# A change to a kernel

A Trainium2 kernel in raw Bass. Each change is traced through the code before it is run; then its result is given, and at the end why.

## The inputs

From the reference program:

~~~python
kernel_name = 'mk_xattn_seq_d4_seqx_r4_3fb1d8'
~~~

The reference program's inputs, by name, type and shape:

~~~text
x: float32 [16, 100, 512]
ctx_2048: float32 [16, 361, 512]
mask_Bx1xSxS2_ff0: float32 [16, 1, 100, 361]
mask_BxS2_bf1: bool [16, 361]
L0_xattn_Wq: float32 [512, 512]
L0_xattn_bq: float32 [512]
L0_xattn_Wk: float32 [512, 128]
L0_xattn_bk: float32 [128]
L0_xattn_Wv: float32 [512, 128]
L0_xattn_bv: float32 [128]
L0_xattn_Wo: float32 [512, 512]
L0_xattn_bo: float32 [512]
L0_xattn_gamma: float32 [512]
L0_xattn_beta: float32 [512]
L1_xattn_ln1_w: float32 [512]
L1_xattn_ln1_b: float32 [512]
L1_xattn_ln2_w: float32 [512]
L1_xattn_ln2_b: float32 [512]
L1_xattn_maa_x: float32 [512]
L1_xattn_maa_w1: float32 [512, 160]
L1_xattn_maa_w2: float32 [5, 32, 512]
L1_xattn_maa_stack: float32 [1, 5, 512]
L1_xattn_time_decay: float32 [512]
L1_xattn_td_w1: float32 [512, 64]
L1_xattn_td_w2: float32 [64, 512]
L1_xattn_u: float32 [32, 16, 1]
L1_xattn_Wr: float32 [512, 512]
L1_xattn_Wk: float32 [512, 512]
L1_xattn_Wv: float32 [512, 512]
L1_xattn_Wg: float32 [512, 512]
L1_xattn_Wo: float32 [512, 512]
L1_xattn_gn_w: float32 [512]
L1_xattn_gn_b: float32 [512]
L1_xattn_ffn_maa_k: float32 [512]
L1_xattn_ffn_maa_r: float32 [512]
L1_xattn_Wfk: float32 [512, 512]
L1_xattn_Wfr: float32 [512, 512]
L1_xattn_Wfv: float32 [512, 512]
L2_xattn_ln1_w: float32 [512]
L2_xattn_ln1_b: float32 [512]
L2_xattn_q_w: float32 [512, 512]
L2_xattn_q_b: float32 [512]
L2_xattn_k_w: float32 [512, 512]
L2_xattn_k_b: float32 [512]
L2_xattn_v_w: float32 [512, 512]
L2_xattn_v_b: float32 [512]
L2_xattn_cproj_w: float32 [512, 512]
L2_xattn_cproj_b: float32 [512]
L2_xattn_ln2_w: float32 [512]
L2_xattn_ln2_b: float32 [512]
L2_xattn_fc_w: float32 [512, 2048]
L2_xattn_fc_b: float32 [2048]
L2_xattn_proj_w: float32 [2048, 512]
L2_xattn_proj_b: float32 [512]
L3_xattn_ln1_w: float32 [512]
L3_xattn_ln1_b: float32 [512]
L3_xattn_ln2_w: float32 [512]
L3_xattn_ln2_b: float32 [512]
L3_xattn_maa_x: float32 [512]
L3_xattn_maa_w1: float32 [512, 160]
L3_xattn_maa_w2: float32 [5, 32, 512]
L3_xattn_maa_stack: float32 [1, 5, 512]
L3_xattn_time_decay: float32 [512]
L3_xattn_td_w1: float32 [512, 64]
L3_xattn_td_w2: float32 [64, 512]
L3_xattn_u: float32 [32, 16, 1]
L3_xattn_Wr: float32 [512, 512]
L3_xattn_Wk: float32 [512, 512]
L3_xattn_Wv: float32 [512, 512]
L3_xattn_Wg: float32 [512, 512]
L3_xattn_Wo: float32 [512, 512]
L3_xattn_gn_w: float32 [512]
L3_xattn_gn_b: float32 [512]
L3_xattn_ffn_maa_k: float32 [512]
L3_xattn_ffn_maa_r: float32 [512]
L3_xattn_Wfk: float32 [512, 512]
L3_xattn_Wfr: float32 [512, 512]
L3_xattn_Wfv: float32 [512, 512]
~~~

## The kernel

This version passes the check below. Parts that the changes do not touch are left out, as marked.

~~~python
from contextlib import ExitStack
import numpy as np
import concourse.bass as bass
from concourse import mybir
F32 = mybir.dt.float32
F32R = mybir.dt.float32r
MASK = mybir.dt.from_np(np.dtype(bool))
ALU = mybir.AluOpType
ACT = mybir.ActivationFunctionType
B, L, S, D = 16, 100, 361, 512
P = 128
C = D // P
T = B * L
NB = 2
N = NB * L
G = B // NB
# ... lines 17 to 19 left out
DM, DD = 32, 64
F = 2048
SC = [(0, 128), (128, 128), (256, S - 256)]
FLT = float(np.finfo(np.float32).max)
ARENA = 53200
# ... lines 25 to 27 left out
        self.sem, self.per = sem, per
    def at(self, i, n=0):
        return i * self.per + n + 1
def ds(i, n):
    return bass.ds(i * n, n)
class Region:
    def __init__(self, arena, start):
        self.arena, self.at = arena, start
    def take(self, *shape):
        n = int(np.prod(shape))
        v = self.arena[:, self.at:self.at + n]
# ... lines 39 to 47 left out
class Core:
    def __init__(self, nc, ctx, dram):
        self.nc, self.ctx, self.dram, self.signals = nc, ctx, dram, []
        self.arena = ctx.enter_context(nc.sbuf_tensor("arena", [P, ARENA], F32))
        r = Region(self.arena, 0)
# ... lines 53 to 59 left out
        self.epsc = r.take(2)
        self.st = r.take(C, 2, B)
        self.own = r.at
# ... lines 63 to 69 stand in the diff
    def new_signal(self, name, per=1):
        self.signals.append(Signal(self.ctx.enter_context(self.nc.semaphore(name)), per))
        return self.signals[-1]
    def part(self, w, m, rows=P):
        return self.psum[0:rows, 2 * w + m // 2, (m % 2) * N:(m % 2) * N + N]
    def load(self, sp, quarters):
        x = self.dram["xT"].rearrange("p (c t) -> p c t", c=C)
        for q in quarters:
            tokens = slice(q * 2 * N, (q + 1) * 2 * N)
            told = self.input_rest if q else self.input_head
            sp.dma_start(self.X[:, :, tokens], x[:, :, tokens]).then_inc(told.sem, 16)
            if q == 1:
# ... lines 82 to 87 stand in the diff
                    sp.wait_ge(*after.early)
                    waited = 1
                if b > after.left and waited < 2:
                    sp.wait_ge(*after.done)
                    waited = 2
            sp.dma_start(self.arena[:, a:b], source(a, b)).then_inc(told(n), 16)
        if after and waited < 2:
# ... lines 95 to 103 stand in the diff
        else:
            eng.wait_ge(self.input_head.sem, self.input_head.at(1))
            eng.wait_ge(self.input_rest.sem, self.input_rest.at(1))
            eng.wait_ge(self.constants.sem, self.constants.at(1))
class Layer:
    def __init__(self, sync, tensor, vector, scalar, gpsimd, done, early, left, pieces):
        self.sync, self.tensor, self.vector, self.scalar, self.gpsimd = sync, tensor, vector, scalar, gpsimd
        self.done, self.early, self.left, self.pieces = done, early, left, pieces
def two(v):
    return v.rearrange("p (a b) n -> p a (b n)", a=2)
def program(nc, dram, out_dram, layers=(0, 1, 2, 3)):
    with ExitStack() as ctx:
        core = Core(nc, ctx, dram)
        shared = RwkvMemory(core)
        stack, after = [], None
        for n in layers:
            if n % 2 == 0:
                stack.append((mha_attention if n else gqa_attention)(core, f"L{n}", after))
            else:
                stack.append(rwkv(core, shared, f"L{n}", 0 if n == 1 else G, after))
            after = stack[-1]
        block = ctx.enter_context(nc.Block())
# ... lines 126 to 132 stand in the diff
            x = out_dram.rearrange("p (c t) -> p c t", c=C)
            with sp.Fori(0, n) as g:
                sp.wait_ge(*done(g))
                sp.dma_start(x[:, :, ds(g, T // n)], core.X[:, :, ds(g, T // n)]).then_inc(core.stored.sem, 16)
# ... lines 137 to 142 stand in the diff
        def _(pe):
            for layer in stack:
                layer.tensor(pe)
# ... lines 146 to 153 left out
def norm_signals(core, name, per=2):
    return [core.new_signal(f"{name}_{n}", per) for n in ("mu", "cen", "sq", "var", "lnv", "rstd", "nrm")]
class Norm:
    def __init__(self, core, told, nth, eps, mean_in, var_in):
        self.core, self.nth, self.eps = core, nth + 1, eps
        self.mean_ps, self.var_ps = (core.bank[b][:, 0:N] for b in (mean_in, var_in))
        self.mu, self.cen, self.sq, self.var, self.lnv, self.rstd, self.nrm = told
    def memory(self, r, rs=None):
        self.yc, self.s2 = r.take(C, N), r.take(C, N)
        self.rs = r.take(N) if rs is None else rs
        return self
    def pe_mean(self, pe, src, i):
        for c in range(C):
            mm = pe.matmul(self.mean_ps, self.core.mean_w, src(c), start=c == 0, stop=c == C - 1)
        mm.then_inc(self.mu.sem, 1)
# ... lines 169 to 175 left out
    def pe_var(self, pe, i):
        pe.wait_ge(self.sq.sem, self.sq.at(i, self.nth))
        for c in range(C):
            mm = pe.matmul(self.var_ps, self.core.mean_w, self.s2[:, c, :], start=c == 0,
                           stop=c == C - 1)
        mm.then_inc(self.var.sem, 1)
    def act_rstd(self, act, i):
        act.wait_ge(self.var.sem, self.var.at(i, self.nth))
        act.activation(self.rs, self.var_ps, ACT.Ln,
                       bias=self.core.epsc[:, self.eps:self.eps + 1]).then_inc(self.lnv.sem, 1)
# ... lines 186 to 193 left out
def project(pe, core, w, weight, src, k_chunks=C, m_chunks=range(C)):
    for m in m_chunks:
        for k in range(k_chunks):
            mm = pe.matmul(core.part(w, m), weight[:, k, m * P:(m + 1) * P], src(k), start=k == 0,
                           stop=k == k_chunks - 1)
    return mm
VEC = ["ln1_w", "ln1_b", "maa_x", "stack0", "stack1", "stack2", "stack3", "stack4", "time_decay", "u", "gn_w",
       "gn_b", "ln2_w", "ln2_b", "ffn_maa_k", "ffn_maa_r", "zero"]
RWKV_SIGNALS = dict(
    weights=16 * 5, weights_back=16 * 4, columns=3, v_out=32,
# ... lines 204 to 211 left out
BACK = DM * 2
class RwkvMemory:
    def __init__(self, core):
        r = Region(core.arena, core.own)
        start = r.at
        self.W = {}
        for n in ("r", "k", "v", "g"):
            self.W[n] = r.take(C, D)
        self.w1 = r.take(C, 5 * DM)
        self.w2 = r.take(D)
        self.low = r.take(D)
# ... lines 223 to 226 left out
        for n in ("o", "fr", "fk", "fv"):
            self.W[n] = r.take(C, D)
        self.start, q = start, C * D
# ... lines 230 to 254 left out
def rwkv(core, m, name, base, after):
# ... lines 256 to 259 left out
    def wait(eng, n, i, k=0):
# ... lines 261 to 267 left out
    def pairs(v, cc):
# ... lines 269 to 280 left out
    def sync(sp):
        n = len(m.front_spans)
        core.load_weights(sp, after, m.front_spans + m.back_spans,
                          lambda a, b: dram[name + "_w"][:, a - m.start:b - m.start],
                          lambda k: sem("weights" if k < n else "weights_back"))
# ... lines 286 to 307 left out
    def turns(eng, body):
        core.wait_before(eng, after)
        wait(eng, "weights", occ + 1)
# ... lines 311 to 319 left out
    def tensor(pe):
        def body(i, g, front, rec, back, tail):
            f, b, t = i + 1, i - 1, i - 2
            def reduce(pair, j):
                wait(pe, "r_states", j, 2 * pair + 2)
                for n in (2 * pair, 2 * pair + 1):
                    cc, q, _, t0 = item(n)
                    rv = m.ring[n % 4].rearrange("p (h c) (b e) -> p h (c b) e", h=2, b=NB)
                    for h in range(2):
                        r0 = 32 * (t0 + h)
                        mm = pe.matmul(psum[r0:r0 + 32, 6, 0:2 * N], core.red_w[:, 24 - 8 * q:56 - 8 * q],
                                       rv[:, h, :, 0:L], start=q == 0, stop=q == 3)
                mm.then_inc(sem("r_states_sum"), 1)
            def project_half(n, src, h, bank, told):
                for j in range(2):
                    for k in range(C):
                        c = 2 * h + j
                        mm = pe.matmul(chunk(bank, j), m.W[n][:, k, c * P:(c + 1) * P], src[:, k, :], start=k == 0,
                                       stop=k == C - 1)
                mm.then_inc(sem(told), 1)
            def heads(weight, src, told):
                for c in range(C):
                    mm = pe.matmul(chunk(4 + c // 2, c % 2), weight, src[:, c, :], start=True, stop=True)
                mm.then_inc(sem(told), 1)
            def mix(x):
                w, th, r0 = (m.w2, m.tha, DM * x) if x < 4 else (m.low, m.thl, BACK)
                for c in range(C):
                    mm = pe.matmul(chunk(4 + c // 2, c % 2), w[r0:r0 + DM, c * P:(c + 1) * P], th[r0:r0 + DM, :],
                                   start=True, stop=True)
                mm.then_inc(sem("mix_sum"), 1)
# ... lines 350 to 411 left out
            if front:
# ... lines 413 to 417 left out
                for k in range(C):
                    mm = pe.matmul(chunk(7, 1, BACK, BACK + DM), m.w1[:, k, P:P + DM], m.xx[:, k, :], start=k == 0,
                                   stop=k == C - 1)
                mm.then_inc(sem("mix_hidden_sum"), 1)
# ... lines 422 to 458 left out
            if front:
                wait(pe, "mixed", f, 2)
                for k in range(C):
                    mm = pe.matmul(chunk(3, 0, 0, DD), m.td1[:, k, :], m.xm[1][:, k, :], start=k == 0, stop=k == C - 1)
                mm.then_inc(sem("decay_hidden_sum"), 1)
# ... lines 464 to 471 left out
            if front:
                wait(pe, "decay_hidden", f, 1)
                wait(pe, "mix_term", f, 16)
                for c in range(C):
                    mm = pe.matmul(chunk(4 + c // 2, c % 2), m.low[0:DD, c * P:(c + 1) * P], m.thl[0:DD, :], start=True,
                                   stop=True)
                mm.then_inc(sem("decay_sum"), 1)
# ... lines 479 to 493 left out
    def vector(dve):
# ... lines 495 to 671 left out
        core.wait_before(dve, after)
        wait(dve, "weights", occ + 1)
# ... lines 674 to 677 left out
    def scalar(act):
        def body(i, g, front, rec, back, tail):
# ... lines 680 to 689 left out
            def decay(j, cc):
                for h in range(2):
                    dst = m.we[:, cc, 2 * h:2 * h + 2].rearrange("p c (b e) -> p (c b) e", b=NB)[:, :, 1:E]
                    act.activation(dst, pairs(m.e1, cc), ACT.Exp, scale=-1.0).then_inc(sem("decay"), 1)
# ... lines 694 to 731 left out
            if back:
# ... lines 733 to 735 left out
                act.activation(two(m.ors), wide[2], ACT.Ln, bias=core.epsc[:, 0:1]).then_inc(sem("head_log_var"), 1)
# ... lines 737 to 794 left out
            if back:
# ... lines 796 to 798 left out
                for c in range(C):
                    act.activation(m.xs2[:, c, :, 1:E], seq(m.n2.yc)[:, c], ACT.Identity, bias=vec("ln2_b", c),
# ... lines 801 to 807 left out
            if front:
                wait(act, "decay_sum", f, 1)
                for c in range(C):
                    act.activation(m.e1[:, c, :], chunk(4 + c // 2, c % 2), ACT.Exp, bias=vec("time_decay", c)).then_inc(
# ... lines 812 to 834 left out
    def gpsimd(pool):
        def body(i, g, front, rec, back, tail):
# ... lines 837 to 840 left out
            for n in range(16):
                if rec:
# ... lines 843 to 845 left out
                    rb = pairs(m.r, n // 8).unsqueeze(1).broadcast_to([P, 2, 2 * NB, L])
# ... lines 847 to 863 left out
def gqa_attention(core, name, after):
    X, part, dram, bank, ident = core.X, core.part, core.dram, core.bank, core.ident
    s = lambda n, per=1: core.new_signal(name + "_" + n, per)
    KV, H, TURNS = P, 64, B // 2
    QUADS = H // 4
    scale = -1.0 / np.sqrt(D // 32)
    parity, one, minus_one = core.hmask[:, 0:2], core.hmask[:, 2:3], core.hmask[:, 3:4]
    r = Region(core.arena, core.own)
    start = r.at
    Wq = r.take(C, D)
    Wk = r.take(C, KV)
    Wv = r.take(C, KV)
    ctxt = [r.take(C, S) for _ in range(2)]
    kT = [r.take(S) for _ in range(2)]
    raw = r.take(S)
    nmask = [r.take(S) for _ in range(2)]
# ... lines 880 to 882 left out
    pT = [r.take(3, 4, 4 * L) for _ in range(2)]
    spread_rden = r.take(4 * L)
    nmx, den, rden, carry = (r.take(H) for _ in range(4))
    rden_rows = r.take(4, 4, 2, 16)
    left = r.at
    Wo = r.take(C, D)
    vec = r.take(26, C)
    bv_rows = r.take(KV)
    w_end = r.at
# ... lines 892 to 894 left out
    s2 = [n.s2.rearrange("p c n -> p (c n)") for n in norms]
    sm = [s2[0][:, 0:S], s2[0][:, S:2 * S], s2[1][:, 0:S], s2[1][:, S:2 * S]]
# ... lines 897 to 903 stand in the diff
    mask_in = s("mask", 32)
    mask_ready, q_masked = s("mask_ready", 2), s("qm", 4)
    k_sum, v_sum, k_ready, v_ready = s("k_sum", 2), s("v_sum", 6), s("k_ready", 2), s("v_ready", 8)
# ... lines 907 to 913 stand in the diff
    pairs = G // 2
    def spans(a, b, n):
        step = -(-(b - a) // n)
        return [(a + k * step, min(b, a + (k + 1) * step)) for k in range(n)]
    def turns(eng, step):
        for q in range(QUADS):
            step(0, q, True, False)
        with eng.Fori(1, TURNS - 1) as t:
            for q in range(QUADS):
                step(t, q, False, False)
        for q in range(QUADS + 6):
            step(TURNS - 1, q, False, True)
    def there(q, first):
# ... lines 927 to 933 stand in the diff
            if not first:
                sp.wait_ge(v_sum.sem, v_sum.at(t, 3 * u - 3))
            sp.dma_start(ctxt[u], dram["ctxT"][bass.ds(b, 1)].rearrange("o p c s -> p (o c) s")).then_inc(
# ... lines 937 to 943 left out
        with sp.Fori(1, TURNS) as t:
            for u in range(2):
                loads(t, sp.snap(2 * t + u), u, False)
# ... lines 947 to 953 stand in the diff
                    pe.wait_ge(q_ready.sem, q_ready.at(t, 4 * u - 4))
                src = lambda k: X[:, k, bass.ds(t * (2 * N) + u * N, N)]
                project(pe, core, 2 + u, Wq, src).then_inc(q_sum.sem, 1)
        if not after:
# ... lines 958 to 966 stand in the diff
                pe.wait_ge(n.sem, n.at(t, 16 * (1 + u // 2)))
                pe.wait_ge(v_ready.sem, v_ready.at(t, 4 * u))
            for k in chunks:
                mm = pe.matmul(bank[6][:, 0:S], Wk[:, k, :], ctxt[u % 2][:, k, :], start=k == 0, stop=k == C - 1)
            if C - 1 in chunks:
                mm.then_inc(k_sum.sem, 1)
        def values(t, u, j, first):
            a, n = SC[j]
            if j == 0:
                pe.wait_ge(k_ready.sem, k_ready.at(t, u + 1))
                if u or not first:
                    pe.wait_ge(rden_spread.sem, rden_spread.at(t, u))
            for k in range(C):
                mm = pe.matmul(bank[6][0:n, j * P:(j + 1) * P], ctxt[u][:, k, a:a + n], Wv[:, k, :], start=k == 0,
                               stop=k == C - 1)
            mm.then_inc(v_sum.sem, 1)
        def spread_reciprocals(t, u, last):
            pe.wait_ge(rden_repeated.sem, rden_repeated.at(t, 2 * u + 2))
            if not (last and u):
                pe.wait_ge(k_ready.sem, k_ready.at(t, u + 2))
            for g in range(4):
                mm = pe.matmul(bank[6][:, g * L:(g + 1) * L], rden_rows[0:L, g].rearrange("l n o d -> l (n o d)"),
                               ident[0:L, 0:L], start=True, stop=True)
# ... lines 990 to 997 stand in the diff
            w = SC[j][1]
            for n in range(4):
                mm = pe.matmul(bank[5][32 * n:32 * n + 32, 0:4 * L], vs[m // 2 % 2][0:w, j, 2 * n + m % 2, :],
                               pT[m % 2][0:w, j, n, :], start=m % 2 == 0 and j == 0, stop=m % 2 == 1 and j == 2)
            if j == 2:
                mm.then_inc(weighted_sum.sem, 1)
        def step(t, q, first, last):
            u, o, g = q // 8, q % 8 // 4, q % 4
            def transposes(pair):
                if not there(q - 1, first):
                    return
                for n in pair:
# ... lines 1010 to 1019 stand in the diff
                    mm.then_inc(probs_transposed.sem, 1)
            if q < QUADS:
                if q % 8 == 0:
                    pe.wait_ge(q_masked.sem, q_masked.at(t, 2 * u + 2))
                    pe.wait_ge(k_ready.sem, k_ready.at(t, u + 1))
                if q or not first:
                    pe.wait_ge(scores_masked.sem, scores_masked.at(t, 4 * q))
                for n in range(4):
                    a = slice(32 * n, 32 * n + 32)
                    pe.matmul(bank[n][0:L, 0:S], qm[u][a, o, g, :], kT[u][a, :], start=True,
# ... lines 1030 to 1037 left out
            if q < QUADS:
# ... lines 1039 to 1042 left out
                if not (last and u):
                    if q % 8 == 4:
                        keys(t, u + 1, (0,))
                    if q % 8 == 5:
                        keys(t, u + 1, (1, 2))
                    if q % 8 == 6:
                        keys(t, u + 1, (3,))
            transposes((2, 3))
# ... lines 1051 to 1056 stand in the diff
            for u in range(2):
                pe.wait_ge(residual_added.sem, residual_added.at(t))
                src = lambda k: qT[:, k, bass.ds(t * (2 * N) + u * N, N)]
# ... lines 1060 to 1072 left out
        with pe.Fori(0, pairs - 1) as t:
            behind_it(t, True)
        behind_it(pairs - 1, False)
    def vector(dve):
        core.wait_before(dve, after)
        dve.wait_ge(weights.sem, weights.at(1))
        for u in range(2):
            dve.memset(vs[u], 0.0).then_inc(zeroed.sem, 1)
        for p in pr:
            dve.memset(p[:, S:3 * P], 0.0).then_inc(zeroed.sem, 1)
        def queries(t):
            for u in range(2):
                dve.wait_ge(q_sum.sem, q_sum.at(t, u + 1))
                for c in range(C):
                    dve.tensor_scalar(qT[:, c, bass.ds(t * (2 * N) + u * N, N)], part(2 + u, c), vec_("bq", c), scale,
                                      ALU.add, ALU.mult).then_inc(q_ready.sem, 1)
        with dve.Fori(0, pairs) as t:
            queries(t)
        def values(t, u):
            dve.wait_ge(v_sum.sem, v_sum.at(t, 3 * u + 3))
            for j0, j1, w in ((0, 2, P), (2, 3, SC[2][1])):
                for odd in range(2):
                    src = bank[6][0:w, j0 * P:j1 * P].rearrange("p (j a o d) -> p j a o d", a=4, o=2, d=16)
                    bias = bv_rows[0:w].rearrange("p (a o d) -> p a o d", a=4, o=2)[:, :, odd]
                    dst = vs[u][0:w, j0:j1].rearrange("p j (a o) d -> p j a o d", o=2)
                    dve.tensor_tensor(dst[:, :, :, odd, 16 * odd:16 * odd + 16], src[:, :, :, odd],
                                      bias.unsqueeze(1).broadcast_to([w, j1 - j0, 4, 16]),
                                      ALU.add).then_inc(v_ready.sem, 1)
        def step(t, q, first, last):
            u = q // 8
            def masked_scores(n):
                if q >= QUADS:
# ... lines 1105 to 1110 left out
                dve.tensor_tensor_reduce(out=sm[n][0:L], in0=bank[n][0:L, 0:S], in1=nmask[u][0:L],
                                         scale=1.0, scalar=FLT, op0=ALU.add, op1=ALU.min,
                                         accum_out=nmx[0:L, k:k + 1]).then_inc(scores_masked.sem, 1)
            def copy(n):
                if not there(q - 1, first):
# ... lines 1116 to 1122 stand in the diff
                                bank[7][:, 0:3 * L].rearrange("p (j l) -> p j l", j=3)).then_inc(copied_by_dve.sem, 1)
            if q < QUADS and q % 8 == 0:
                dve.wait_ge(mask_ready.sem, mask_ready.at(t, u + 1))
# ... lines 1126 to 1131 stand in the diff
                dve.reciprocal(rden[0:L, c:c + 32], den[0:L, c:c + 32]).then_inc(reciprocal_ready.sem, 1)
            masked_scores(3)
            copy(3)
            if q < QUADS and q % 8 == 3:
                values(t, u)
            if q % 8 == 4:
                if there(q - 12, first):
                    dve.wait_ge(weighted_sum.sem, weighted_sum.at(t, 2 * u))
                    dve.wait_ge(rden_spread.sem, rden_spread.at(t, u))
                    dve.tensor_tensor(qT[:, :, bass.ds(t * (2 * L) + (u - 1) * L, L)],
                                      bank[5][:, 0:4 * L].rearrange("p (h l) -> p h l", h=4),
# ... lines 1143 to 1148 left out
        def residual(t):
            for u in range(2):
                dve.wait_ge(out_sum.sem, out_sum.at(t, u + 1))
                x = xo(t, u)
                for c in range(C):
                    dve.scalar_tensor_tensor(x[:, c, :], part(2 + u, c), vec_("bo", c), x[:, c, :], ALU.add,
# ... lines 1155 to 1165 left out
        with dve.Fori(0, pairs - 1) as t:
            behind_it(t, True)
        behind_it(pairs - 1, False)
    def scalar(act):
        core.wait_before(act, after)
        act.wait_ge(weights.sem, weights.at(1))
        def keys(t, u):
            act.wait_ge(k_sum.sem, k_sum.at(t, u + 1))
            act.activation(kT[u % 2], bank[6][:, 0:S], ACT.Identity, bias=vec_("bk", 0)).then_inc(k_ready.sem, 1)
        def step(t, q, first, last):
            u = q // 8
            def exponential(n):
                if q >= QUADS:
                    return
                k = 4 * q + n
# ... lines 1181 to 1183 left out
                act.activation(pr[k % 8][0:L, 0:S], sm[n][0:L], ACT.Exp, bias=nmx[0:L, k:k + 1],
                               scale=-1.0, accum_out=den[0:L, k:k + 1]).then_inc(exp_ready.sem, 1)
            def copy(n):
                if not there(q - 1, first):
                    return
                m = (q - 1) // 4
                act.wait_ge(probs_transposed.sem, probs_transposed.at(t, 4 * (q - 1) + n + 1))
# ... lines 1191 to 1203 stand in the diff
            if q % 8 == 1 and there(q - 8, first):
                act.wait_ge(rden_sum.sem, rden_sum.at(t, u))
                act.wait_ge(attention_ready.sem, attention_ready.at(t, u - 1))
                act.activation(spread_rden, bank[6][:, 0:4 * L], ACT.Copy).then_inc(rden_spread.sem, 1)
            exponential(2)
            exponential(3)
            copy(2)
        keys(0, 0)
        act.wait_ge(zeroed.sem, zeroed.at(1))
        turns(act, step)
        with act.Fori(0, pairs) as t:
            for u in range(2):
                norms[u].act_square(act, t)
            for u in range(2):
                norms[u].act_rstd(act, t)
            for u in range(2):
                norms[u].wait_scaled(act, t)
                for c in range(C):
# ... lines 1222 to 1228 stand in the diff
                                   parity[:, o:o + 1].unsqueeze(2).broadcast_to([P, C, L]),
                                   ALU.mult).then_inc(q_masked.sem, 1)
# ... lines 1231 to 1233 left out
            pool.tensor_tensor(nmask[u][0:L], raw[0:L], minus_one[0:L].broadcast_to([L, S]),
# ... lines 1235 to 1246 left out
        with pool.Fori(1, TURNS) as t:
# ... lines 1248 to 1253 left out
    return Layer(sync, tensor, vector, scalar, gpsimd, (norm_ready.sem, norm_ready.at(pairs)),
                 (attention_ready.sem, attention_ready.at(TURNS)), left,
                 (pairs, lambda t: (norm_ready.sem, norm_ready.at(t, 8))))
def mha_attention(core, name, after):
    X, part, dram, bank, ident = core.X, core.part, core.dram, core.bank, core.ident
    s = lambda n, per=1: core.new_signal(name + "_" + n, per)
    H, TURNS = 32, B // 2
    QUADS = H // 4
    scale = -1.0 / np.sqrt(D // 16)
    r = Region(core.arena, core.own)
    start = r.at
    Wq = r.take(C, D)
    Wk = r.take(C, D)
    Wv = r.take(C, D)
    Wo = r.take(C, D)
    vec = r.take(26, C)
    w_end = r.at
# ... lines 1271 to 1274 left out
    ctxt = [r.take(C, S) for _ in range(2)]
    kT = [r.take(C, S) for _ in range(2)]
    nmask = [r.take(S) for _ in range(2)]
    vs = [r.take(3, D) for _ in range(2)]
    qs = [r.take(C, L) for _ in range(2)]
    pr = [r.take(3 * P) for _ in range(8)]
    pT = [r.take(3, 4, L) for _ in range(2)]
    nmx, den, rden, carry = (r.take(H) for _ in range(4))
    masks = r.take(B * S // 4).bitcast(MASK)
    r2 = Region(core.arena, over)
    fc = r2.take(C, F)
    pj = r2.take(F // P, D)
    hid = [r2.take(F // P, N) for _ in range(2)]
    left = start + 3 * C * D
# ... lines 1289 to 1291 left out
    sm = [s2[0][:, 0:S], s2[0][:, S:2 * S], s2[1][:, 0:S], s2[1][:, S:2 * S]]
    VN = ["ln1_w", "ln1_b", "q_b", "k_b", "v_b", "cproj_b", "ln2_w", "ln2_b", "proj_b"]
    def vec_(n, c):
        return vec[:, VN.index(n), c:c + 1]
    weights = s("weights", 64)
    q_sum, q_ready, q_normed = s("q_sum", 2), s("q_ready", 8), s("q_normed", 8)
    ctx_in, mask_in = [s(f"ctx{u}", 16) for u in range(2)], s("mask", 16)
    mask_ready, q_copied = s("mask_ready", 2), s("q_copied", 2)
    k_sum, v_sum, k_ready, v_ready = s("k_sum", 8), s("v_sum", 6), s("k_ready", 8), s("v_ready", 6)
    zeroed = s("zeroed", 8)
    scores_ready, scores_masked, exp_ready = s("scores", H), s("scores_masked", H), s("exp", H)
    reciprocal_ready, probs_ready, probs_transposed = s("reciprocal", QUADS), s("probs", H), s("probs_transposed", H)
    copied_by_act, copied_by_dve = s("copied_by_act", H // 2), s("copied_by_dve", H // 2)
    weighted_sum, attention_ready = s("weighted_sum", QUADS), s("attention_ready", 2)
# ... lines 1306 to 1308 left out
    pairs = G // 2
# ... lines 1310 to 1312 left out
    def spans(a, b, n):
        step = -(-(b - a) // n)
        return [(a + k * step, min(b, a + (k + 1) * step)) for k in range(n)]
    def turns(eng, step):
        for q in range(QUADS):
            step(0, q, True, False)
        with eng.Fori(1, TURNS - 1) as t:
            for q in range(QUADS):
                step(t, q, False, False)
        for q in range(QUADS + 2):
            step(TURNS - 1, q, False, True)
    def there(q, first):
        return q < QUADS and (q >= 0 or not first)
    def sync(sp):
        core.load_weights(sp, after, spans(start, left, 2) + spans(left, w_end, 2),
                          lambda a, b: dram[name + "_w"][:, a - start:b - start], lambda k: weights.sem)
        every = dram["mask2"].rearrange("b s -> (b s)").unsqueeze(0).broadcast_to([L, B * S])
        sp.dma_start(masks[0:L], every).then_inc(mask_in.sem, 16)
        def loads(t, b, u, first):
            if not first:
                sp.wait_ge(v_sum.sem, v_sum.at(t, 3 * u - 3))
            sp.dma_start(ctxt[u], dram["ctxT"][bass.ds(b, 1)].rearrange("o p c s -> p (o c) s")).then_inc(
# ... lines 1335 to 1346 left out
    def tensor(pe):
        core.wait_before(pe, after)
        pe.wait_ge(weights.sem, weights.at(1))
# ... lines 1350 to 1355 left out
        def queries(t, first):
            for u in range(2):
                if not first:
                    pe.wait_ge(q_ready.sem, q_ready.at(t, 4 * u - 4))
                pe.wait_ge(q_normed.sem, q_normed.at(t, 4 * u + 4))
                project(pe, core, 2 + u, Wq, lambda k: yq[u][:, k, :]).then_inc(q_sum.sem, 1)
# ... lines 1362 to 1368 left out
        pe.wait_ge(q_ready.sem, q_ready.at(pairs))
        def key_part(t, u, c, k):
            if k == 0:
                if c == 0:
                    pe.wait_ge(ctx_in[u % 2].sem, ctx_in[u % 2].at(t, 16 * (1 + u // 2)))
                if c >= 2:
                    pe.wait_ge(k_ready.sem, k_ready.at(t, 4 * u + c - 1))
                else:
                    pe.wait_ge(v_ready.sem, v_ready.at(t, 3 * u - c))
            mm = pe.matmul(bank[6 + c % 2][:, 0:S], Wk[:, k, c * P:(c + 1) * P], ctxt[u % 2][:, k, :],
                           start=k == 0, stop=k == C - 1)
            if k == C - 1:
                mm.then_inc(k_sum.sem, 1)
        def value_part(t, u, j, k):
            a, n = SC[j]
            if k == 0:
                if j < 2:
                    pe.wait_ge(k_ready.sem, k_ready.at(t, 4 * u + 3 + j))
                else:
                    pe.wait_ge(v_ready.sem, v_ready.at(t, 3 * u + 1))
            mm = pe.matmul(bank[6 + j % 2][0:n, :], ctxt[u % 2][:, k, a:a + n], Wv[:, k, :], start=k == 0,
                           stop=k == C - 1)
            if k == C - 1:
                mm.then_inc(v_sum.sem, 1)
        def scores(t, q, first):
# ... lines 1394 to 1396 left out
            pe.wait_ge(k_ready.sem, k_ready.at(t, 4 * u + c + 1))
            if q or not first:
                pe.wait_ge(scores_masked.sem, scores_masked.at(t, 4 * q))
            for n in range(4):
                a = slice(32 * n, 32 * n + 32)
                pe.matmul(bank[n][0:L, 0:S], qs[u][a, c, :], kT[u][a, c, :], start=True, stop=True).then_inc(scores_ready.sem, 1)
        def weighted(t, q):
            u, c = q // 4, q % 4
            pe.wait_ge(copied_by_act.sem, copied_by_act.at(t, 2 * q + 2))
            pe.wait_ge(copied_by_dve.sem, copied_by_dve.at(t, 2 * q + 2))
# ... lines 1407 to 1409 left out
            for j, (a, w) in enumerate(SC):
                for n in range(4):
                    h = 4 * c + n
                    mm = pe.matmul(bank[5][32 * n:32 * n + 32, c * L:(c + 1) * L], vs[u % 2][0:w, j, 32 * h:32 * h + 32],
                                   pT[q % 2][0:w, j, n, :], start=j == 0, stop=j == 2)
            mm.then_inc(weighted_sum.sem, 1)
        def transposes(t, q, n, first):
            h = 4 * q + n
            pe.wait_ge(probs_ready.sem, probs_ready.at(t, h + 1))
            if h or not first:
                if n % 2 == 0:
                    pe.wait_ge(copied_by_dve.sem, copied_by_dve.at(t, h // 2))
                else:
                    pe.wait_ge(copied_by_act.sem, copied_by_act.at(t, h // 2 + 1))
            for j in range(3):
                mm = pe.transpose(bank[4][:, j * L:(j + 1) * L], pr[h % 8][0:L, j * P:(j + 1) * P], ident[0:L, 0:L])
            mm.then_inc(probs_transposed.sem, 1)
# ... lines 1427 to 1452 left out
        def behind_it(t, more):
# ... lines 1454 to 1465 left out
            for q in range(8):
# ... lines 1467 to 1475 left out
                for m in range(4):
                    j = (q % 4) * 4 + m
                    for k in range(C):
                        mm = pe.matmul(part(2 + q % 2, m), fc[:, k, j * P:(j + 1) * P], norms[u].yc[:, k, :],
                                       start=k == 0, stop=k == C - 1)
                mm.then_inc(fc_sum.sem, 1)
# ... lines 1482 to 1489 left out
    def vector(dve):
        core.wait_before(dve, after)
        dve.wait_ge(weights.sem, weights.at(1))
        for p in pr:
            dve.memset(p[:, S:3 * P], 0.0).then_inc(zeroed.sem, 1)
# ... lines 1495 to 1500 left out
        def queries(t):
            for u in range(2):
                dve.wait_ge(q_sum.sem, q_sum.at(t, u + 1))
                for c in range(C):
                    dve.tensor_scalar(qT[:, c, bass.ds(t * (2 * N) + u * N, N)], part(2 + u, c), vec_("q_b", c), scale,
                                      ALU.add, ALU.mult).then_inc(q_ready.sem, 1)
# ... lines 1507 to 1514 left out
        def value_chunk(t, u, j):
            w = SC[j][1]
            dve.wait_ge(v_sum.sem, v_sum.at(t, 3 * u + j + 1))
            dve.tensor_copy(vs[u % 2][0:w, j], bank[6 + j % 2][0:w, :]).then_inc(v_ready.sem, 1)
        def step(t, q, first, last):
            u, more = q // 4, q < QUADS and not (last and q // 4)
            def copy(n):
                if not there(q - 1, first):
                    return
                dve.wait_ge(probs_transposed.sem, probs_transposed.at(t, 4 * (q - 1) + n + 1))
                if n == 1 and (q >= 3 or not first):
                    dve.wait_ge(weighted_sum.sem, weighted_sum.at(t, q - 2))
                dve.tensor_copy(pT[(q - 1) % 2][:, :, n],
                                bank[4][:, 0:3 * L].rearrange("p (j l) -> p j l", j=3)).then_inc(copied_by_dve.sem, 1)
# ... lines 1529 to 1596 left out
    def scalar(act):
        core.wait_before(act, after)
        act.wait_ge(weights.sem, weights.at(1))
        def norm_ahead(t, first):
# ... lines 1601 to 1604 left out
            for u in range(2):
# ... lines 1606 to 1608 left out
                for c in range(C):
                    act.activation(yq[u][:, c, :], norms[u].yc[:, c, :], ACT.Identity, bias=vec_("ln1_b", c),
                                   scale=vec_("ln1_w", c)).then_inc(q_normed.sem, 1)
# ... lines 1612 to 1614 left out
        def keys(t, u, c):
            act.wait_ge(k_sum.sem, k_sum.at(t, 4 * u + c + 1))
            act.activation(kT[u % 2][:, c, :], bank[6 + c % 2][:, 0:S], ACT.Identity,
                           bias=vec_("k_b", c)).then_inc(k_ready.sem, 1)
        def step(t, q, first, last):
            u = q // 4
            def copy(n):
                if not there(q - 1, first):
                    return
                act.wait_ge(probs_transposed.sem, probs_transposed.at(t, 4 * (q - 1) + n + 1))
                if n == 0 and (q >= 3 or not first):
                    act.wait_ge(weighted_sum.sem, weighted_sum.at(t, q - 2))
                act.activation(pT[(q - 1) % 2][:, :, n], bank[4][:, 0:3 * L].rearrange("p (j l) -> p j l", j=3),
                               ACT.Copy).then_inc(copied_by_act.sem, 1)
# ... lines 1629 to 1648 left out
        with act.Fori(0, pairs) as t:
# ... lines 1650 to 1653 left out
            for u in range(2):
                norms[u].wait_scaled(act, t + behind)
                for c in range(C):
                    y = norms[u].yc[:, c, :]
                    act.activation(y, y, ACT.Identity, bias=vec_("ln2_b", c),
                                   scale=vec_("ln2_w", c)).then_inc(norm_ready.sem, 1)
            for q in range(8):
                act.wait_ge(fc_sum.sem, fc_sum.at(t, q + 1))
                for m in range(4):
                    j = (q % 4) * 4 + m
                    act.activation(hid[q // 4][:, j, :], part(2 + q % 2, m), GELU,
                                   bias=vec[:, 9 + j // 4, j % 4:j % 4 + 1]).then_inc(hidden_ready.sem, 1)
    def gpsimd(pool):
        pool.wait_ge(q_ready.sem, q_ready.at(pairs))
# ... lines 1668 to 1677 left out
    return Layer(sync, tensor, vector, scalar, gpsimd, (mlp_added.sem, mlp_added.at(pairs)),
                 (attention_ready.sem, attention_ready.at(TURNS)), left,
                 (pairs, lambda t: (mlp_added.sem, mlp_added.at(t, 8))))
# ... lines 1681 to 1757 left out
def kernel(**inputs):
# ... lines 1759 to 1762 left out
    dram = {n: nc.dram_tensor(n, a.shape, mybir.dt.from_np(a.dtype), kind="ExternalInput").ap()
            for n, a in arrays.items()}
    dram["v_rows"] = nc.dram_tensor("v_rows", [2 * G, 2, P, 4 * E], F32, kind="Internal").ap()
# ... lines 1766 to 1770 left out
~~~

## The check

Each version is built for the chip and then run in the instruction-level simulator with its race detector on. The run must end, and the outputs must be finite and agree with the reference within bounds. A version can fail by a data race, a semaphore race, a deadlock, NaN or inf, wrong values, a read of memory that it has not written, or a refusal by the build. The simulator fills memory that was never written with NaN and refuses most reads of bytes that still belong to an earlier tile.

## Change 1, to the kernel above

~~~diff
--- before.py
+++ after.py
@@ -63,7 +63,7 @@
         self.psum = ctx.enter_context(nc.psum_tensor("psum", [P, 8, 512], F32))
         self.bank = [self.psum[:, i, :] for i in range(8)]
         self.wide = [self.psum[:, 2 * i:2 * i + 2, 0:2 * N] for i in range(4)]
-        self.input_head = self.new_signal("input_head", 16)
+        self.input_head = self.new_signal("input_head", 32)
         self.input_rest = self.new_signal("input_rest", 48)
         self.constants = self.new_signal("constants", 16)
         self.stored = self.new_signal("stored", 16)
@@ -82,6 +82,9 @@
                 sp.dma_start(self.arena[:, C * T:self.own], self.dram["const"]).then_inc(self.constants.sem, 16)
     def load_weights(self, sp, after, spans, source, told):
         waited = 0
+        if not after:
+            (a, b), spans = spans[0], spans[1:]
+            sp.dma_start(self.arena[:, a:b], source(a, b)).then_inc(self.input_head.sem, 16)
         for n, (a, b) in enumerate(spans):
             if after:
                 if b <= after.left and waited == 0:
@@ -95,9 +98,9 @@
             sp.wait_ge(*after.done)
         if not after:
             self.load(sp, (1, 2, 3))
-    def lead(self, sp):
+    def lead(self, pool):
         for s in self.signals:
-            sp.sem_inc(s.sem, 1)
+            pool.sem_inc(s.sem, 1)
     def wait_before(self, eng, after):
         if after:
             eng.wait_ge(*after.done)
@@ -126,7 +129,6 @@
         @block.sync
         def _(sp):
             core.load(sp, (0,))
-            core.lead(sp)
             for layer in stack:
                 layer.sync(sp)
             n, done = after.pieces
@@ -137,6 +139,7 @@
             sp.wait_ge(core.stored.sem, core.stored.at(n))
         @block.gpsimd
         def _(pool):
+            core.lead(pool)
             for layer in stack:
                 layer.gpsimd(pool)
         @block.tensor
@@ -897,7 +900,7 @@
     VN = ["bq", "bk", "bv", "bo", "gamma", "beta"]
     def vec_(n, c):
         return vec[:, VN.index(n), c:c + 1]
-    weights = s("weights", 64)
+    weights = s("weights", 48 if after else 32)
     q_sum = s("q_sum", 2)
     q_ready = s("q_ready", 8)
     ctx_in = [s(f"ctx{u}", 16) for u in range(2)]
@@ -907,7 +910,7 @@
     zeroed = s("zeroed", 10)
     scores_ready, scores_masked, exp_ready = s("scores", H), s("scores_masked", H), s("exp", H)
     probs_transposed = s("probs_transposed", H)
-    copied_by_act, copied_by_dve = s("copied_by_act", 3 * QUADS), s("copied_by_dve", QUADS)
+    copied_by_act, copied_by_dve = s("copied_by_act", H // 2), s("copied_by_dve", H // 2)
     weighted_sum, reciprocal_ready, rden_repeated = s("weighted_sum", 4), s("reciprocal", 2), s("rden_repeated", 4)
     rden_sum, rden_spread, attention_ready = s("rden_sum", 2), s("rden_spread", 2), s("attention_ready", 2)
     out_sum, residual_added, norm_ready = s("out_sum", 2), s("residual_added", 8), s("norm_ready", 8)
@@ -927,7 +930,7 @@
         return q < QUADS and (q >= 0 or not first)
     def sync(sp):
         n = C * D + 2 * C * KV
-        core.load_weights(sp, after, spans(start, start + n, 2) + spans(left, w_end, 2),
+        core.load_weights(sp, after, [(start, start + C * D), (start + C * D, start + n), (left, w_end)],
                           lambda a, b: dram[name + "_w"][:, a - start:b - start] if b <= start + n else
                           dram[name + "_w"][:, n + a - left:n + b - left], lambda k: weights.sem)
         def loads(t, b, u, first):
@@ -947,7 +950,7 @@
     def tensor(pe):
         if after:
             core.wait_before(pe, after)
-        pe.wait_ge(weights.sem, weights.at(1))
+            pe.wait_ge(weights.sem, weights.at(1))
         def queries(t, first):
             for u in range(2):
                 if not first:
@@ -958,9 +961,9 @@
             pe.wait_ge(core.input_head.sem, core.input_head.at(1))
         queries(0, True)
         core.wait_before(pe, after)
-        with pe.Fori(1, pairs) as t:
+        pe.wait_ge(weights.sem, weights.at(1))
+        with pe.Fori(1, pairs - 1) as t:
             queries(t, False)
-        pe.wait_ge(q_ready.sem, q_ready.at(pairs))
         def keys(t, u, chunks):
             if 0 in chunks:
                 n = ctx_in[u % 2]
@@ -990,8 +993,8 @@
             mm.then_inc(rden_sum.sem, 1)
         def weighted(t, m, j):
             if j == 0:
-                pe.wait_ge(copied_by_act.sem, copied_by_act.at(t, 12 * m + 12))
-                pe.wait_ge(copied_by_dve.sem, copied_by_dve.at(t, 4 * m + 4))
+                pe.wait_ge(copied_by_act.sem, copied_by_act.at(t, 8 * m + 8))
+                pe.wait_ge(copied_by_dve.sem, copied_by_dve.at(t, 8 * m + 8))
                 if m % 2 == 0:
                     pe.wait_ge(v_ready.sem, v_ready.at(t, 4 * (m // 2) + 4))
                     pe.wait_ge(attention_ready.sem, attention_ready.at(t, m // 2))
@@ -1010,10 +1013,10 @@
                     h = 4 * (q - 1) + n
                     pe.wait_ge(exp_ready.sem, exp_ready.at(t, h + 1))
                     if h >= 2 or not first:
-                        if n == 1:
-                            pe.wait_ge(copied_by_dve.sem, copied_by_dve.at(t, q - 1))
+                        if n % 2 == 0:
+                            pe.wait_ge(copied_by_act.sem, copied_by_act.at(t, h // 2))
                         else:
-                            pe.wait_ge(copied_by_act.sem, copied_by_act.at(t, 3 * (q - 1) + max(0, n - 1)))
+                            pe.wait_ge(copied_by_dve.sem, copied_by_dve.at(t, h // 2))
                     for j in range(3):
                         mm = pe.transpose(bank[4 + 3 * (n % 2)][:, j * L:(j + 1) * L], pr[h % 8][0:L, j * P:(j + 1) * P],
                                           ident[0:L, 0:L])
@@ -1051,6 +1054,8 @@
             if q < QUADS and q % 8 == 1:
                 values(t, u, 0, first)
         keys(0, 0, range(C))
+        queries(pairs - 1, False)
+        pe.wait_ge(q_ready.sem, q_ready.at(pairs))
         turns(pe, step)
         pe.wait_ge(attention_ready.sem, attention_ready.at(TURNS))
         def output(t):
@@ -1116,7 +1121,7 @@
                     return
                 m = (q - 1) // 4
                 dve.wait_ge(probs_transposed.sem, probs_transposed.at(t, 4 * (q - 1) + n + 1))
-                if (q - 1) % 4 == 0 and (m >= 2 or not first):
+                if n == 1 and (q - 1) % 4 == 0 and (m >= 2 or not first):
                     dve.wait_ge(weighted_sum.sem, weighted_sum.at(t, m - 1))
                 at = L * ((q - 1) % 4)
                 dve.tensor_copy(pT[m % 2][:, :, n, at:at + L],
@@ -1126,6 +1131,7 @@
             masked_scores(0)
             masked_scores(1)
             masked_scores(2)
+            copy(1)
             if q % 8 == 0 and there(q - 8, first):
                 c = 32 * ((u - 1) % 2)
                 dve.wait_ge(exp_ready.sem, exp_ready.at(t, 32 * u))
@@ -1191,13 +1197,12 @@
                 if n == 0 and (q - 1) % 4 == 0 and (m >= 2 or not first):
                     act.wait_ge(weighted_sum.sem, weighted_sum.at(t, m - 1))
                 at = L * ((q - 1) % 4)
-                act.activation(pT[m % 2][:, :, n, at:at + L], bank[4 + 3 * (n % 2)][:, 0:3 * L].rearrange("p (j l) -> p j l", j=3),
+                act.activation(pT[m % 2][:, :, n, at:at + L], bank[4][:, 0:3 * L].rearrange("p (j l) -> p j l", j=3),
                                ACT.Copy).then_inc(copied_by_act.sem, 1)
             if q < QUADS and q % 8 == 0 and (u or not first):
                 act.wait_ge(reciprocal_ready.sem, reciprocal_ready.at(t, u - 1))
             exponential(0)
             copy(0)
-            copy(1)
             exponential(1)
             if q < QUADS and q % 8 == 7 and not (last and u):
                 keys(t, u + 1)
@@ -1222,7 +1227,7 @@
                     act.activation(X[:, c, bass.ds(t * (2 * N) + u * N, N)], norms[u].yc[:, c, :], ACT.Identity,
                                    bias=vec_("beta", c), scale=vec_("gamma", c)).then_inc(norm_ready.sem, 1)
     def gpsimd(pool):
-        pool.wait_ge(q_ready.sem, q_ready.at(pairs))
+        pool.wait_ge(q_ready.sem, q_ready.at(1))
         def masked(t, u, first):
             for o in range(2):
                 pool.tensor_tensor(qm[u][:, o], qT[:, :, bass.ds(t * (2 * L) + u * L, L)],
~~~

### Trace

1. The hunks in order.
- `input_head` goes from 16 to 32 per unit.
- `load_weights` without `after` sends span 0 on `input_head` and drops it from the list.
- `lead` moves from the sync queue to the pool queue.
- gqa `weights` is `48 if after else 32`. The spans become Wq, then Wk+Wv, then `(left, w_end)`.
- `copied_by_act` and `copied_by_dve` are now 32 each per turn (H = 64).
- The PE `weights` wait moves behind `queries(0, True)`.
- The query loop shrinks to `Fori(1, pairs - 1)`. The `q_ready.at(pairs)` wait and the last `queries` come after `keys(0, 0, range(C))`.
- `weighted` and `transposes` get new counts.
- DVE gains `copy(1)` and ACT loses it, and ACT reads only bank 4.
- The pool first waits for `q_ready.at(1)`.

2. Input and weight counts. `at(i, n)` is `i * per + n + 1`, the 1 coming from `lead`. PE waits for `input_head.at(1)` = 33, which is 1 + 16 (X quarter 0) + 16 (Wq). Every contribution is needed, so Wq and tokens 0 to 399 have landed before `queries(0, True)`, which reads exactly those. `weights.at(1)` is 33 = 1 + 2 × 16 for the two remaining spans. The default layers start with 0, where `after` is None, so 32 is right. Only a program starting with layer 1 would lack 16 of its 16 × 5.

3. Span sources. With n = 2048 + 1024 = 3072, span 1 ends at `start + n` and takes the first branch of the lambda. Span `(left, w_end)` takes `n + a - left`. The column offsets join without a gap, and each arena column of the weights is written once.

4. `lead` on the pool. Could a wait be met without the lead increment? A wait for k + 1 would then need one producer increment more, so it is late and never early. The old placement on the sync queue was equally concurrent with compute increments, but that alone closes nothing. What matters is that the increments are additive and the final totals exact. The pool runs `lead` before any of its own waits, so nothing blocks it.

5. Copy counts. h = 4(q-1)+n. ACT copies n = 0, 2 from bank 4 and DVE copies n = 1, 3 from bank 7.
- At q = 1: n = 0 and 1 have h < 2 and skip the wait. n = 2 waits for one ACT copy, and n = 3 for one DVE copy.
- At q = 8: n = 0 has h = 28 and waits for 14, the ACT copies of quads 0 to 6. n = 1 waits for 14 DVE copies, and n = 3 (h = 31) waits for 15.
- At q = 0 of a later turn: h = -4 gives -2, the copies before quad 15 of the turn before.

Each wait covers the last reader of its bank. `weighted` waits for 8m + 8 on each side, four quads of two copies.

6. pT reuse. DVE now waits for `weighted_sum` at `n == 1` only. `copy(3)` of the same quad sits behind that wait in DVE's queue, so it inherits it. ACT holds its wait at `n == 0`, ahead of `copy(2)`.

7. Can the added `copy(1)` deadlock? At q = 8 DVE waits for transpose 30, before the reciprocal. That transpose needs exp 30, issued by ACT in step 7, plus 14 earlier DVE copies. It does not need ACT past its `reciprocal_ready` wait at q = 8. No cycle appears in the printed waits.

8. Pool with `q_ready.at(1)`. Turn 0 reads qT columns 0 to 199, written by pair 0. DVE produced those after waiting for constants and weights, so `parity` is covered too. Later turns depend on waits in left-out lines. PE starts scores only after `q_ready.at(pairs)`, which limits any masking throttled by scores.

9. The moved PE block. `pairs` = 8 // 2 = 4, so the loop runs t = 1, 2. `project(pe, core, 2 + u, ...)` writes `part(2 + u, m)`, which is bank `2 * (2 + u) + m // 2`: banks 4, 5 for u = 0 and banks 6, 7 for u = 1. In the last trip t = 2, u = 1 fills banks 6 and 7, and DVE then reads them in `dve.tensor_scalar(... part(2 + u, c) ...)` after `q_sum.at(2, 2)`.

The next PE work is `keys(0, 0, range(C))`, with `pe.matmul(bank[6][:, 0:S], Wk...)`. Which wait keeps it behind DVE's read of bank 6? Its waits are `ctx_in[0]` at 17, a DMA completion, and `v_ready.at(0, 0)` = 1, which `lead` alone satisfies. The last `q_ready` wait on PE was at t = 2, u = 1: `at(2, 0)`, covering only pairs 0 and 1. The removed `q_ready.at(pairs)` was the ordering. PE may therefore write columns 0 to 360 of bank 6 while DVE reads columns 0 to 399 of it.

The context DMA does not close this, since no printed line makes its issue depend on DVE. The Trainium skill's PSUM page says two engines on one bank and quadrant at once collide, so matmul order on PE is no protection against a DVE reader.

10. The other side of the same move. `queries(pairs - 1, False)` with u = 1 writes bank 6 again. It waits for `q_ready.at(3, 0)`, which is DVE's work through t = 2. ACT reads bank 6 in `act.activation(kT[u % 2], bank[6][:, 0:S], ...)` and signals `k_ready`. No `k_ready` wait stands between `keys(0, 0)` and this projection, since PE's first one is inside `turns`. This second conflict is unordered as well: a PE write against an ACT read. The matmuls of u = 0 lie between, but that is elapsed time rather than a semaphore.

11. Weighing. Counts, spans, copy split and pT reuse hold. Two unordered bank 6 conflicts come from the relocated key projection, and both occur in the first layer before any turn. Wrong keys or queries could follow on some timings, but the missing order exists on every schedule. The race detector should report a data race on PSUM bank 6 first.

Verdict before the run: it fails with a data race (chance of passing: 4 in 100).

### Result

The version failed with a semaphore race.

~~~text
SemaphoreRace: DVE (I-16861) waits for semaphore $189 L0_q_sum >= 2, which can be met by Pool (I-1144) (incremented it to 1), PE (I-1963) (incremented it to 2) and also by PE (I-1963) (incremented it to 2), PE (I-1979) (incremented it to 3): on hardware the wait may pass after either.
~~~

## Trying a fix

DVE (I-16861) waits for `q_sum.at(0, 1)` = 2. One pair of increments is Pool (I-1144), the lead, to 1, with PE (I-1963), u = 0, to 2. The other is PE (I-1963) with PE (I-1979), u = 1, if the lead comes late. Moving `lead` to Pool set this off: on sync it preceded the weight DMAs that PE awaited. Now `input_head.at(1)` = 33 proves only that signal's own lead, issued before `q_sum`'s. It is enough that PE comes after every lead. Issuing `input_head`'s lead last supplies this for the first waits of PE, DVE and ACT and keeps `lead` on Pool. Steps 9 and 10 found a separate bank 6 ordering fault around `keys`. Two waits mend that: `q_ready` through pair 2 before it, `k_ready` after it.

~~~diff
--- before.py
+++ after.py
@@ -100,5 +100,5 @@
             self.load(sp, (1, 2, 3))
     def lead(self, pool):
-        for s in self.signals:
+        for s in sorted(self.signals, key=lambda s: s is self.input_head):
             pool.sem_inc(s.sem, 1)
     def wait_before(self, eng, after):
@@ -1054,5 +1054,7 @@
             if q < QUADS and q % 8 == 1:
                 values(t, u, 0, first)
+        pe.wait_ge(q_ready.sem, q_ready.at(pairs - 1))
         keys(0, 0, range(C))
+        pe.wait_ge(k_ready.sem, k_ready.at(0, 1))
         queries(pairs - 1, False)
         pe.wait_ge(q_ready.sem, q_ready.at(pairs))
~~~

The wait for 33 needs all three contributions to `input_head`, so it now follows every other lead in Pool's order. The waits for `q_ready` 25 and `k_ready` 2 separate the readers of bank 6 from the next PE writes. ACT reaches `keys(0, 0)` without needing the last query pair, so no cycle appears. The remaining risk lies in left-out waits for copies, masks and scratch reuse, which the first message may have hidden. Chance of passing: 84 in 100.

The patched version passed the check.

The run confirms that the semaphore race is gone; the patched version was not run on a chip. No run tested the bank 6 waits alone. The patch cures both but gives up overlap: `k_ready` also holds u = 0 of the last `queries`, which writes banks 4 and 5. The reordered lead removes a race that would not spoil data, and the two waits order conflicts on bank 6 that are real by the printed code. `mha_attention` still declares `weights` as 64, one span too many if it starts a program.

## Why change 1 failed

The rule, stated by the message, is that different sets of increments must not meet one wait. An increment that the wait does not count is safe when it is ordered after the wait, or after the increments that the wait counts. PE (I-1979) came after PE (I-1963), but neither after DVE's wait nor after the lead. Before the change PE's first wait was `weights.at(1)`, whose total implied every lead.

By the code's arithmetic this fault alone is checker only: both sets contain u = 0's increment, so a missing lead makes the wait late, never early. The message says that on hardware the wait may pass after either, but both cases leave the data ready.

The trace in hindsight. Step 4 went wrong. It asked whether a wait could be met without the lead, answered "it is late and never early", and stopped. That protects the data but does not make the meeting set unique. It also called the sync placement "equally concurrent", although lead, then weight DMA, then PE's `weights` wait ordered it.

Step 2 counted 33 correctly but did not ask which other leads that total proves. The order in which the signals are created showed the answer before the run: the lead of `input_head` is issued before that of `q_sum`. Keeping the `weights` wait in front of `queries(0, True)` would not have helped, since the lead of `weights` also comes before that of `q_sum`. Step 2 also has a false "Only": a program starting with layer 2 would lack 16 as well, since one of the four spans would go to `input_head`. For a program starting with layer 1 it names the wrong signal: `load_weights` counts its spans after the first is dropped, so with the five front spans that `weights=16 * 5` implies, `weights` still gets five and `weights_back` lacks 16 of its 16 × 4. The default layers do not reach this.

Steps 9 and 10 named a different fault. By the printed waits it is real: `at(2, 0)` = 17 covers two pairs, and nothing printed orders DVE's or ACT's reads of bank 6 against PE's next writes. No run shows it, since the first check stopped at the semaphore race and the patched version already had both waits. Step 11 was therefore wrong that a data race on bank 6 would be reported first, and wrong to call the key projection relocated: the last `queries` and the `q_ready.at(pairs)` wait moved behind it. On a chip such an overlap would be a bank collision, by the Trainium skill's PSUM page.

To carry over. When an initial semaphore increment moves to another queue, or the first wait of an engine moves, check whether the total this wait demands proves every initial increment on the semaphores the engine then raises. Where it does not, an increment that a wait does not count is still safe when it is ordered after that wait or after the increments it counts. An extra increment that only delays waits can still be a semaphore race for the checker.
